# A change to a kernel

A Trainium2 kernel in raw Bass. Each change is traced through the code before it is run; then its result is given, and at the end why.

## The inputs

From the reference program:

~~~python
kernel_name = 'mk_seq_preln_d1_jaxref_r8_f91847'
_drawn_inputs = setup_inputs
def setup_inputs(seed: int=0):
    np.random.seed(seed)
    _w = jnp.asarray
    def _L0_attn_setup():
        import jax, jax.numpy as jnp
        import numpy as np
        H = 8
        LN_EPS = 1e-05
        key = jax.random.key(seed)
        ks = jax.random.split(key, 4)
        B, S, D = (4, 256, 128)
        x = jax.random.normal(ks[0], (B, S, D), dtype=jnp.float32)
        sc = 1.0 / np.sqrt(D)
        Wq = jax.random.normal(ks[1], (D, D), dtype=jnp.float32) * sc
        Wk = jax.random.normal(ks[2], (D, D), dtype=jnp.float32) * sc
        Wv = jax.random.normal(ks[3], (D, D * H), dtype=jnp.float32) * sc
        return {'x': x, 'Wq': Wq, 'bq': jnp.zeros((D,), jnp.float32), 'Wk': Wk, 'bk': jnp.zeros((D,), jnp.float32), 'Wv': Wv, 'bv': jnp.zeros((D * H,), jnp.float32), 'gamma': jnp.ones((D,), jnp.float32), 'beta': jnp.zeros((D,), jnp.float32)}
    _L0_attn_in = _L0_attn_setup()
    def _L0_ffn_setup():
        import jax, jax.numpy as jnp
        import numpy as np
        E = 8
        TOP_K = 2
        D = 128
        DFF = 4 * D
        key = jax.random.key(seed)
        ks = jax.random.split(key, 6)
        b, s = (4, 128)
        x = jax.random.normal(ks[0], (b, s, D), dtype=jnp.float32)
        centroids = jax.random.normal(ks[1], (E, D), dtype=jnp.float32)
        W1 = jax.random.normal(ks[2], (E, D, DFF), dtype=jnp.float32) * (1.0 / np.sqrt(D))
        b1 = jax.random.normal(ks[3], (E, DFF), dtype=jnp.float32) * 0.01
        W2 = jax.random.normal(ks[4], (E, DFF, D), dtype=jnp.float32) * (1.0 / np.sqrt(DFF))
        b2 = jax.random.normal(ks[5], (E, D), dtype=jnp.float32) * 0.01
        return {'x': x, 'centroids': centroids, 'W1': W1, 'b1': b1, 'W2': W2, 'b2': b2}
    _L0_ffn_in = _L0_ffn_setup()
    _d = {'L0_attn_x': _L0_attn_in['x'], 'L0_attn_Wq': _L0_attn_in['Wq'], 'L0_attn_bq': _L0_attn_in['bq'], 'L0_attn_Wk': _L0_attn_in['Wk'], 'L0_attn_bk': _L0_attn_in['bk'], 'L0_attn_Wv': _L0_attn_in['Wv'], 'L0_attn_bv': _L0_attn_in['bv'], 'L0_attn_gamma': _L0_attn_in['gamma'], 'L0_attn_beta': _L0_attn_in['beta'], 'L0_ffn_centroids': _L0_ffn_in['centroids'], 'L0_ffn_W1': _L0_ffn_in['W1'], 'L0_ffn_b1': _L0_ffn_in['b1'], 'L0_ffn_W2': _L0_ffn_in['W2'], 'L0_ffn_b2': _L0_ffn_in['b2']}
    _x0 = _d['L0_attn_x']
    _d['L0_attn_x'] = jax.random.normal(jax.random.fold_in(jax.random.key(seed), 1), (32, 256, 128), dtype=_x0.dtype)
    del _x0
    return _d
def setup_inputs(seed=0):
    import zlib
    import numpy as np
    out = dict(_drawn_inputs(seed))
    spreads = {'L0_attn_bq': (0.0, 0.1),
     'L0_attn_bk': (0.0, 0.8),
     'L0_attn_bv': (0.0, 0.1),
     'L0_attn_gamma': (1.0, 0.2),
     'L0_attn_beta': (0.0, 0.1)}
    factors = {'L0_ffn_b1': 8.0, 'L0_ffn_b2': 8.0}
    for name, (base, spread) in spreads.items():
        noise = np.random.default_rng([zlib.crc32(name.encode()), seed]).standard_normal(out[name].shape)
        drawn = base * np.exp(spread * noise) if base else spread * noise
        out[name] = jnp.asarray(drawn.astype(out[name].dtype))
    for name, factor in factors.items():
        out[name] = (out[name] * factor).astype(out[name].dtype)
    return out
~~~

## The kernel

This version passes the check below. Parts that the changes do not touch are left out, as marked.

~~~python
from contextlib import ExitStack
import concourse.bass as bass
from concourse import mybir
ALU = mybir.AluOpType
ACT = mybir.ActivationFunctionType
AX = mybir.AxisListType
F32 = mybir.dt.float32
F32R = mybir.dt.float32r
BF16 = mybir.dt.bfloat16
I32 = mybir.dt.int32
U32 = mybir.dt.uint32
P = 128
B, S, D = 32, 256, 128
H = 8
DK = D // H
EPS = 1e-5
TILES = B * S // P
RING = 4
M_ROW = 96
E = 8
DFF = 4 * D
FC = DFF // P
TOP_K = 2
SLOTS = 512
ROWS = B * S
REGION = ROWS + SLOTS
FFN_TILES = (ROWS * TOP_K + E * (SLOTS - 1)) // SLOTS
EARLY_PAIRS = 11
EARLY_TILES = (EARLY_PAIRS * 512 * TOP_K - E * (SLOTS - 1)) // SLOTS
LATE_TILES = FFN_TILES - EARLY_TILES
FIRST_LATE = min(EARLY_TILES, 13)
WIDTH = D + 2
def build(nc, x_in, Wq, bq, Wk, bk, Wv, bv, gamma, beta, cent, W1, b1, W2, b2, out):
    with ExitStack() as ctx:
        def sb(name, shape, dt=F32):
            return ctx.enter_context(nc.sbuf_tensor(name, shape, dt))
        def sem(name):
            return ctx.enter_context(nc.semaphore(name))
# ... lines 39 to 96 left out
        before = sb("before", [P, P], BF16)
# ... lines 98 to 117 left out
        passed = sb("passed", [P, FFN_TILES, E])
        passed_end = sb("passed_end", [P, FFN_TILES, E])
        tile_e = sb("tile_e", [P, FFN_TILES])
        tile_start = sb("tile_start", [P, FFN_TILES])
        tile_k = sb("tile_k", [P, FFN_TILES])
        tile_row = sb("tile_row", [P, FFN_TILES])
        table = sb("table", [P, FFN_TILES, 2], I32)
        pad_start = sb("pad_start", [P, E], I32)
        pad_rows = sb("pad_rows", [P, SLOTS // P, WIDTH])
        slots = nc.dram_tensor("slots", (E * REGION + SLOTS, WIDTH), F32).ap()
        comb = nc.dram_tensor("comb", (P, TILES, TOP_K, D), F32).ap()
        w_split = nc.dram_tensor("w_split", (E, P, 2, 2, DFF), F32).ap()
        w_lo = sb("w_lo", [P, 2, DFF], F32R)
        b_all = sb("b_all", [P, E, FC + 1])
        b_cur = [sb(f"b_cur{n}", [P, FC + 1]) for n in range(4)]
        tick = [sb(f"tick{n}", [P, 1]) for n in range(3)]
        gate_row = [sb(f"gate_row{n}", [P, SLOTS // P, 2]) for n in range(4)]
        ps_max = [ctx.enter_context(nc.psum_tensor(f"ps_max{n}", [P, 2, S], F32)) for n in range(2)]
        ps_st = [ctx.enter_context(nc.psum_tensor(f"ps_st{n}", [P, 2, S], F32)) for n in range(2)]
        ps_av = ctx.enter_context(nc.psum_tensor("ps_av", [P, 2, S], F32))
        ps_proj = ctx.enter_context(nc.psum_tensor("ps_proj", [P, 512], F32))
        ps_mv = ctx.enter_context(nc.psum_tensor("ps_mv", [P, 512], F32))
        ps_route = ctx.enter_context(nc.psum_tensor("ps_route", [P, 512], F32))
        norm_loaded, qk_loaded, v_loaded = sem("norm_loaded"), sem("qk_loaded"), sem("v_loaded")
        qk_ready, wv_ready = sem("qk_ready"), sem("wv_ready")
        const_ready, dve_const = sem("const_ready"), sem("dve_const")
        q_rest_ready, k_rest_ready = sem("q_rest_ready"), sem("k_rest_ready")
        v_rest_ready = sem("v_rest_ready")
        x_loaded = [sem(f"x_loaded{n}") for n in range(2)]
        bn_ready = sem("bn_ready")
        mv_ready = sem("mv_ready")
# ... lines 149 to 165 left out
        exp_done = sem("exp_done")
        av_done = sem("av_done")
        att_ready = sem("att_ready")
        rden_ready = sem("rden_ready")
# ... lines 170 to 172 left out
        b_loaded = sem("b_loaded")
        tabling, early_ready, late_ready = sem("tabling"), sem("early_ready"), sem("late_ready")
        padded = sem("padded")
        y_loaded = [sem(f"y_loaded{n}") for n in range(4)]
        w1_loaded = [sem(f"w1_loaded{n}") for n in range(2)]
        w2_loaded = [sem(f"w2_loaded{n}") for n in range(2)]
        raw1_loaded, raw2_loaded = sem("raw1_loaded"), sem("raw2_loaded")
        w1_hi_ready, w1_lo_ready, w1_saved = sem("w1_hi_ready"), sem("w1_lo_ready"), sem("w1_saved")
        w2_hi_ready, w2_lo_ready, w2_saved = sem("w2_hi_ready"), sem("w2_lo_ready"), sem("w2_saved")
        comb_loaded = [sem(f"comb_loaded{n}") for n in range(4)]
        pair_summed, summed = sem("pair_summed"), sem("summed")
        b_placed = [sem(f"b_placed{n}") for n in range(4)]
        yT2_psum, y_hi_ready, y_lo_ready = sem("yT2_psum"), sem("y_hi_ready"), sem("y_lo_ready")
        h_psum, h_f32_ready, h_hi_ready, h_lo_ready = sem("h_psum"), sem("h_f32_ready"), sem("h_hi_ready"), sem("h_lo_ready")
        o_psum, oT_ready, o_tok_psum, res_ready = sem("o_psum"), sem("oT_ready"), sem("o_tok_psum"), sem("res_ready")
        added = [sem(f"added{n}") for n in range(4)]
        ticked, added_ticked = sem("ticked"), sem("added_ticked")
        gate_row_ready = sem("gate_row_ready")
        cent_loaded = sem("cent_loaded")
        centT_psum, centT_ready = sem("centT_psum"), sem("centT_ready")
        iota_ready = sem("iota_ready")
        floats_ready = sem("floats_ready")
        route_const = sem("route_const")
        bn2_ready, mv2_ready = sem("bn2_ready"), sem("mv2_ready")
        var2_ready, rstd2_ready = sem("var2_ready"), sem("rstd2_ready")
        y_ready, y_copied = sem("y_ready"), sem("y_copied")
        yT_psum, yT_ready = sem("yT_psum"), sem("yT_ready")
        logits_ready, expn_ready = sem("logits_ready"), sem("expn_ready")
        gating = sem("gating")
        picked_ready = sem("picked_ready")
        rank_ready = sem("rank_ready")
        filled, slots_known = sem("filled"), sem("slots_known")
        scattered = [[sem(f"scattered{n}_{k}") for k in range(TOP_K)] for n in range(2)]
        GATING = 11
        def wait(eng, s, value):
            if not isinstance(value, int) or value > 0:
                eng.wait_ge(s, value)
        class Period:
            def __init__(self, i, r):
                self.i, self.r, self.fixed = i, r, isinstance(i, int)
                self.odd = r % 2 == 1
            def batch(self, lag):
                o = self.r - lag
                b = self.i * 4 + o
                if self.fixed and not 0 <= b < B:
                    return None
                return b, self.i + o // 4, o % 4
            def pair(self, lead):
                o = self.r + lead
                assert o % 2 == 0
                n = self.i * 2 + o // 2
                if self.fixed and not 0 <= n < B // 2:
                    return None
                return n, (o // 2) % 2
            def expert(self, lag):
                e = self.i - lag
                return None if self.fixed and not 0 <= e < E else e
        def same_parity(t, lead):
            return t.i + (t.r + lead) // 4
        def periods(eng, body, end=35):
            for j in range(-4, 12):
                body(Period(j // 4, j % 4))
            with eng.Fori(3, 6) as i:
                for r in range(4):
                    body(Period(i, r))
            for j in range(24, end):
                body(Period(j // 4, j % 4))
        def cols(t, first, count):
            pattern = "p h t s -> p (h t s)" if len(t.shape) == 4 else "p h s -> p (h s)"
            return t[:].rearrange(pattern)[:, first * 512:(first + count) * 512]
        w_raw = Wv_raw[:].rearrange("p (w f) -> p w f", w=2)
# ... lines 244 to 264 left out
        class Step:
            def __init__(self, i, r):
                self.i, self.r, self.fixed = i, r, isinstance(i, int)
                step = 4 * i + r if self.fixed else FFN_TILES
                self.first, self.start = step == -1, step == 0
                self.early = self.round(35 + step, 35)
                self.drain = self.round(34 + step, 35)
                self.last = self.round(34, 34) if step in (-1, 0) else None
            def round(self, j, first):
                return Period(j // 4, j % 4) if first <= j <= 40 else None
            def tile(self, lead):
                o = self.r + lead
                n = self.i * 4 + o
                if self.fixed and not 0 <= n < FFN_TILES:
                    return None
                return n, self.i + o // 4, o % 4
        def steps(eng, body):
            last = (FFN_TILES - 3) // 4
            for t in range(-2, 12):
                body(Step(t // 4, t % 4))
            with eng.Fori(3, last) as i:
                for r in range(4):
                    body(Step(i, r))
            for t in range(4 * last, FFN_TILES + 2):
                body(Step(t // 4, t % 4))
        def since(n, back):
            return not isinstance(n, int) or n >= back
        def loads(i, r, ring):
            return 16 * (i + 1) if ring == 4 else 16 * (i * 2 + r // 2 + 1)
        def tile_of(n, c):
            return X1[:, bass.ds(n * 4 + c, 1), :].rearrange("p o d -> p (o d)")
        block = ctx.enter_context(nc.Block())
        @block.sync
        def _(sp):
            xt = x_in.rearrange("b (c p) d -> p (b c) d", p=P)
            out_t = out.rearrange("b (c p) d -> p (b c) d", p=P)
            def load_x(n, par):
                sp.dma_start(X1[:, bass.ds(n * 4, 4), :], xt[:, bass.ds(n * 4, 4), :]).then_inc(x_loaded[par], 16)
            def save_split(e, which, saved):
                for part, src in enumerate((w_hi, w_lo[:])):
                    sp.dma_start(w_split[bass.ds(e, 1), :, which, part, :].rearrange("e p f -> p (e f)"),
                                 src[:, which, :].bitcast(F32)).then_inc(saved, 16)
# ... lines 307 to 317 left out
            def expert_of(n):
                return sp.value_load(table[0:1, bass.ds(n, 1), 1:2].rearrange("p a b -> p (a b)"), min_val=0, max_val=E - 1)
            def split_of(e, which):
                return w_split[bass.ds(e, 1), :, which, :, :].rearrange("e p v f -> p (e v f)")
            def load_w1(n, r):
                e = expert_of(n)
                if since(n, 2):
                    sp.wait_ge(h_psum, 4 * (n - 1))
                sp.dma_start(w1_buf[r % 2].bitcast(F32), split_of(e, 0)).then_inc(w1_loaded[r % 2], 16)
            def load_y(n, i, r):
                row = sp.value_load(table[0:1, bass.ds(n, 1), 0:1].rearrange("p a b -> p (a b)"), min_val=0, max_val=E * REGION)
                if not since(n, 1):
                    for m in range(2):
                        for k in range(TOP_K):
                            sp.wait_ge(scattered[m][k], 64 * ((EARLY_PAIRS + 1 - m) // 2))
                    sp.wait_ge(av_done, 62)
                if not since(n, FIRST_LATE + 1) and n == FIRST_LATE:
                    sp.wait_ge(padded, 16 * (E + 1))
                    for m in range(2):
                        for k in range(TOP_K):
                            sp.wait_ge(scattered[m][k], 64 * B // 4)
                if since(n, 4):
                    sp.wait_ge(yT2_psum, n - 3)
                    sp.wait_ge(gate_row_ready, n - 3)
                sp.dma_start(y_tile[r], slots[bass.ds(row, SLOTS), :].rearrange("(c p) w -> p c w", p=P)).then_inc(y_loaded[r], 16)
            def pad(e):
                start = sp.value_load(pad_start[0:1, e:e + 1], min_val=e * REGION, max_val=e * REGION + ROWS)
                sp.dma_start(slots[bass.ds(start, SLOTS), :].rearrange("(c p) w -> p c w", p=P),
                             pad_rows[:]).then_inc(padded, 16)
            def body(t):
                if t.fixed and t.i == 1 and t.r == 0:
                    sp.wait_ge(route_const, 7)
                    sp.dma_start(slots.rearrange("(c p) w -> p c w", p=P)[:, E * REGION // P:, :], pad_rows[:]).then_inc(padded, 16)
                if not t.odd:
                    p = t.pair(6)
                    if p and not (t.fixed and p[0] < 2):
                        wait(sp, bn_ready, 4 * (p[0] - 1))
                        load_x(*p)
                nb = t.batch(-1)
                if nb:
                    b, bi, slot = nb
                    n = bi * 2 + slot // 2
                    par = (slot // 2) % 2
                    wait(sp, q_lo_ready, n + 1)
                    if t.fixed and b < RING:
                        sp.wait_ge(q_rest_ready, b + 1)
                        sp.wait_ge(k_rest_ready, b + 1)
                    wait(sp, st_ready, 8 * b - 24)
                    half = slice((slot % 2) * S, (slot % 2) * S + S)
                    def place(stack, part, src):
                        sp.dma_start(stack[slot][part:part + 4 * DK:4, :, :].rearrange("p h s -> p (h s)").bitcast(F32),
                                     src[par][:, half].bitcast(F32)).then_inc(stack_placed[slot], 16)
                    for part, qs in enumerate((q_hi, q_lo, q_hi)):
                        place(q_stack, part, qs)
                    wait(sp, k_hi_ready, n + 1)
                    for part in range(2):
                        place(k_stack, part, k_hi)
                    wait(sp, k_lo_ready, n + 1)
                    place(k_stack, 2, k_lo)
                if t.r == 0 and t.expert(0) is not None:
                    if t.fixed and t.i == 0:
                        sp.wait_ge(wv_ready, 2)
                    wait(sp, w1_lo_ready, t.i)
                    sp.dma_start(w_raw[:, 0, :], W1[bass.ds(t.i, 1)].rearrange("e d f -> d (e f)")).then_inc(raw1_loaded, 16)
                if t.r == 1 and t.expert(1) is not None:
                    wait(sp, w2_lo_ready, t.i)
                    save_split(t.i - 1, 1, w2_saved)
                if t.r == 2 and t.expert(0) is not None:
                    wait(sp, w2_lo_ready, t.i)
                    sp.dma_start(w_raw[:, 1, :], W2[bass.ds(t.i, 1)].rearrange("e (p f) d -> p (e f d)", p=P)).then_inc(raw2_loaded, 16)
                if t.r == 3 and t.expert(0) is not None:
                    wait(sp, w1_lo_ready, t.i + 1)
                    save_split(t.i, 0, w1_saved)
# ... lines 391 to 394 left out
            periods(sp, body)
            sp.wait_ge(early_ready, 1)
            sp.wait_ge(w1_saved, 32 * E)
            sp.wait_ge(st_ready, 8 * 29)
            load_w1(0, 0)
            def load(t):
                step = t.i * 4 + t.r
                if t.tile(2):
                    load_y(*t.tile(2))
                if t.tile(1):
                    n, i, r = t.tile(1)
                    e = expert_of(n)
                    if since(n, 4):
                        sp.wait_ge(oT_ready, n - 3)
                    elif not since(n, 1):
                        sp.wait_ge(b_loaded, 32)
                    sp.dma_start(b_cur[r][:], b_all[:, bass.ds(e, 1), :].rearrange("p a b -> p (a b)")).then_inc(b_placed[r], 16)
                if t.tile(2) and since(t.tile(2)[0], 1):
                    load_w1(t.tile(2)[0], t.r + 2)
                if t.tile(1):
                    if since(n, 2):
                        sp.wait_ge(o_psum, n - 1)
                    elif not since(n, 1):
                        sp.wait_ge(w2_saved, 32 * E)
                        sp.wait_ge(st_ready, 8 * 30)
                    sp.dma_start(w2_buf[r % 2].bitcast(F32), split_of(e, 1)).then_inc(w2_loaded[r % 2], 16)
                if t.fixed and 7 <= step <= 10:
                    if step == 7:
                        sp.wait_ge(late_ready, 1)
                    for e in range(2 * step - 14, 2 * step - 12):
                        pad(e)
# ... lines 426 to 434 left out
        def _(pool):
            pool.memset(minus_half[:], -0.5).then_inc(const_ready, 1)
            pool.memset(ident[:], 0.0).then_inc(const_ready, 1)
            pool.wait_ge(const_ready, 2)
            pool.affine_select(out=ident[:], in_=ident[:], compare_op=ALU.not_equal, fill=1.0, base=0,
                               pattern=[[-1, P]], channel_multiplier=1).then_inc(const_ready, 1)
            def set_stack(n):
                pool.memset(k_stack[n][:].bitcast(F32), 1.0).then_inc(k_rest_ready, 1)
            def set_v_and_route():
                for n in range(2):
                    pool.memset(v_aug[n][:], 1.0).then_inc(v_rest_ready, 1)
                pool.iota(expert_i[:], pattern=[[1, E]], base=0, channel_multiplier=0).then_inc(iota_ready, 1)
                pool.iota(region_i[:], pattern=[[REGION, E]], base=0, channel_multiplier=0).then_inc(iota_ready, 1)
                pool.iota(token_i[:], pattern=[[TOP_K, 4]], base=0, channel_multiplier=TOP_K * TILES).then_inc(iota_ready, 1)
                pool.iota(tile_i[:], pattern=[[1, FFN_TILES]], base=0, channel_multiplier=0).then_inc(iota_ready, 1)
                pool.memset(ones_bf[:], 1.0).then_inc(route_const, 1)
                pool.memset(ones_e[:], 1.0).then_inc(route_const, 1)
                pool.memset(picked[:], 0.0).then_inc(route_const, 1)
                pool.memset(pad_rows[:], 0.0).then_inc(route_const, 1)
                pool.memset(tick[0][:], 0.0).then_inc(route_const, 1)
                pool.wait_ge(route_const, 5)
                pool.affine_select(out=before[:], in_=ones_bf[:], compare_op=ALU.is_gt, fill=0.0, base=0,
                                   pattern=[[1, P]], channel_multiplier=-1).then_inc(route_const, 1)
                pool.memset(pad_rows[:, :, D + 1].bitcast(I32), 2 * TOP_K * ROWS).then_inc(route_const, 1)
            def by_part(w, which):
                return w[:, which, :].rearrange("p (f u) -> p f u", f=FC)
            def raw_by_part(which):
                pattern = "p (u f) -> p f u" if which == 0 else "p (f u) -> p f u"
                return w_raw[:, which, :].rearrange(pattern, f=FC)
            def split_hi(which):
                ones = ones_e[:, 0:1].unsqueeze(2).to_broadcast([P, FC, P])
                return pool.tensor_tensor(by_part(w_hi, which), raw_by_part(which), ones, ALU.mult)
            def split_lo(which):
                return pool.tensor_tensor(by_part(w_lo, which), raw_by_part(which), by_part(w_hi, which).bitcast(F32), ALU.subtract)
            def body(t):
                ln1 = None if t.odd else t.pair(4)
                ln2 = t.pair(-5) if t.odd else None
                if ln1:
                    wait(pool, var_ready, ln1[0] + 1)
                    wait(pool, z_ready, ln1[0])
                    pool.tensor_tensor(rstd[:], var_e[:], minus_half[:], ALU.pow).then_inc(rstd_ready, 1)
                    wait(pool, rstd_ready, ln1[0] + 1)
                    pool.tensor_tensor(shift[:], neg_mean[:], rstd[:], ALU.mult).then_inc(shift_ready, 1)
                k, pr = (0, t.pair(-9)) if t.odd else (1, t.pair(-10))
                nb = t.batch(3)
                step = 4 * t.i + t.r - 35 if t.fixed else -1
                def scatter(first, last):
                    if not pr:
                        return
                    n, par_s = pr
                    if first == 0:
                        wait(pool, slots_known, n + 1)
                        if nb:
                            wait(pool, av_done, 2 * nb[0] + 2)
                        if step >= 2:
                            pool.wait_ge(h_psum, 4 * step)
                        wait(pool, ticked, 2 * n + k)
                        pool.tensor_tensor(tick[1][:], tick[0][:], tick[0][:], ALU.add).then_inc(ticked, 1)
                    for c in range(first, last):
                        if c == 2 and step >= 1:
                            pool.wait_ge(h_psum, 4 * step + 1)
                        pool.indirect_dma_start(slots, bass.IndirectOffsetOnAxis(slot_idx[par_s][:, k, c:c + 1], 0),
                                                y_row[par_s][k][:, c, :], None).then_inc(scattered[par_s][k], 16)
                scatter(0, 1)
                if nb:
                    b, bi, slot = nb
                    par = slot % 2
                    wait(pool, rden_ready, b + 1)
                    pool.tensor_tensor(att_n[par][:], att[par][:, :, :, 0:DK],
                                       rden[par][:].unsqueeze(3).to_broadcast([P, 2, 8, DK]),
                                       ALU.mult).then_inc(att_n_ready, 1)
                scatter(1, 2)
                if nb:
                    wait(pool, att_n_ready, b + 1)
                    xs = X1[:, bass.ds(b * 2, 2), :]
# ... lines 510 to 517 left out
                if ln2:
                    wait(pool, rstd2_ready, ln2[0] + 1)
                    pool.tensor_tensor(shift2[:], neg_mean2[:], rstd2[:], ALU.mult).then_inc(shift2_ready, 1)
                if t.r == 1 and t.expert(0) is not None:
                    wait(pool, w1_saved, 32 * t.i)
                    wait(pool, raw1_loaded, 16 * (t.i + 1))
                    split_hi(0).then_inc(w1_hi_ready, 1)
                if t.r == 2 and t.expert(0) is not None:
                    wait(pool, w1_hi_ready, t.i + 1)
                    split_lo(0).then_inc(w1_lo_ready, 1)
                if t.r == 3 and t.expert(0) is not None:
                    wait(pool, w2_saved, 32 * t.i)
                    wait(pool, raw2_loaded, 16 * (t.i + 1))
                    split_hi(1).then_inc(w2_hi_ready, 1)
                if t.r == 0 and t.expert(1) is not None:
                    wait(pool, w2_hi_ready, t.i)
                    split_lo(1).then_inc(w2_lo_ready, 1)
                if t.fixed and t.i == -1:
                    if t.r == 0:
                        for n in range(RING):
                            set_stack(n)
                    if t.r == RING - 1:
                        set_v_and_route()
            periods(pool, body)
            comb_rows = comb.rearrange("p c k d -> (p c k) d")
            last_row = pool.to_reg(TOP_K * ROWS - 1)
            def combine(t):
                if t.early:
                    body(t.early)
                if t.tile(-2):
                    n, i, r = t.tile(-2)
                    pool.wait_ge(res_ready, n + 1)
                    pool.wait_ge(gate_row_ready, n + 1)
                    if since(n, 1):
                        pool.wait_ge(added_ticked, n)
                    pool.tensor_tensor(tick[2][:], tick[0][:], tick[0][:], ALU.add).then_inc(added_ticked, 1)
                    for c in range(SLOTS // P):
                        if t.early and c % 2 == 0:
                            pool.wait_ge(h_psum, 4 * (n + 2) + 2 + c // 2)
                        if not t.early and c > 0 and not (t.fixed and n + 3 >= FFN_TILES):
                            products = 4 * (n + 3) + c if t.fixed else pool.to_reg(4 * (n + 3) + c)
                            pool.wait_ge(late_ready, 1)
                            pool.wait_ge(h_psum, products)
                        pool.indirect_dma_start(
                            comb_rows, bass.IndirectOffsetOnAxis(gate_row[r][:, c, 1:2].bitcast(I32), 0),
                            res[r][:, c * P:(c + 1) * P], None, bounds_check=last_row,
                            oob_is_err=False).then_inc(added[r], 16)
            steps(pool, combine)
        @block.scalar
        def _(act):
            act.wait_ge(centT_psum, 1)
            act.activation(centT[:], ps_route[:, 0:E], ACT.Copy).then_inc(centT_ready, 1)
            act.wait_ge(qk_loaded, 4 * 16)
            act.activation(Wq_p[:].rearrange("p (d h) -> p d h", h=H),
                           Wq_raw[:].rearrange("p (h d) -> p d h", h=H), ACT.Copy).then_inc(qk_ready, 1)
            act.activation(Wk_p[:].rearrange("p (d h) -> p d h", h=H),
                           Wk_raw[:].rearrange("p (h d) -> p d h", h=H), ACT.Copy).then_inc(qk_ready, 1)
            act.wait_ge(norm_loaded, 2 * 16)
            def exps(t, h):
                nb = t.batch(2)
                if nb:
                    b, bi, slot = nb
                    if h == 0:
                        wait(act, av_done, 2 * b - 2)
                    wait(act, st_ready, 8 * b + h + 1)
                    act.activation(probs[slot % 2][:, h, :, :], ps_st[h % 2][:], ACT.Exp,
                                   scale=DK ** -0.5).then_inc(exp_done, 1)
            def body(t, units=range(H)):
                prep = t.pair(3) if t.odd else None
                prep_k = None if t.odd else t.pair(2)
                ry = None if t.odd else t.pair(-6)
                rl = t.pair(-7) if t.odd else None
                for h in units:
                    exps(t, h)
# ... lines 592 to 601 left out
                    if h in (1, 2) and ry:
                        ny, py = ry
                        if h == 1:
                            wait(act, shift2_ready, ny + 1)
                            if not (t.fixed and ny < 2):
                                act.wait_ge(scattered[py][0], 64 * same_parity(t, -6))
                        for c in range(2 * h - 2, 2 * h):
# ... lines 609 to 617 left out
                    if h == 1 and t.batch(1):
                        b, bi, slot = t.batch(1)
                        wait(act, maxT_ready, b + 1)
                        if not (t.fixed and b < 2):
                            o = slot - 2
                            act.wait_ge(m_placed[o % 4], 16 * (bi + o // 4 + 1))
# ... lines 624 to 640 left out
                    if h == 5 and prep:
                        n, par = prep
                        wait(act, q_proj, n + 1)
                        if not (t.fixed and n < 2):
                            for o in (t.r + 3 - 4, t.r + 3 - 3):
                                act.wait_ge(stack_placed[o % 4], 96 * (t.i + o // 4 + 1))
# ... lines 647 to 651 left out
                    if h == 6 and rl:
                        nl, pl = rl
                        wait(act, y_ready, nl + 1)
                        if not (t.fixed and nl < 2):
                            act.wait_ge(scattered[pl][1], 64 * same_parity(t, -7))
                        act.activation(y_row[pl][1][:, :, 0:D], y_row[pl][0][:, :, 0:D], ACT.Copy).then_inc(y_copied, 1)
            periods(act, body, 34)
            def hidden(t, f):
                if t.tile(0):
                    n, i, r = t.tile(0)
# ... lines 662 to 664 left out
                    act.wait_ge(h_psum, 4 * n + f + 1)
                    if not (t.fixed and 4 * n + f < 2):
                        act.wait_ge(h_lo_ready, 4 * n + f - 1)
                    act.activation(h_f32[f % 2], ps_h[f], ACT.Gelu, bias=b_cur[r][:, f:f + 1]).then_inc(h_f32_ready, 1)
                    if f == 0 and since(n, 2):
                        act.wait_ge(o_psum, n - 1)
                    act.activation(h_hi[par][f], ps_h[f], ACT.Gelu, bias=b_cur[r][:, f:f + 1]).then_inc(h_hi_ready, 1)
            def body_b(t):
# ... lines 673 to 675 left out
                if t.tile(1):
                    n, i, r = t.tile(1)
# ... lines 678 to 694 left out
        def _(pe):
            pe.wait_ge(const_ready, 3)
            pe.wait_ge(cent_loaded, 16)
            pe.transpose(ps_route[:, 0:E], cent_raw[:], ident[0:E, 0:E]).then_inc(centT_psum, 1)
            def max_unit(t, k):
                nb = t.batch(0)
                if nb:
                    b, bi, slot = nb
                    if k == 0:
                        pe.wait_ge(stack_placed[slot], 96 * (bi + 1))
# ... lines 705 to 711 left out
            def st_unit(t, h):
                nb = t.batch(2)
                if nb:
                    b, bi, slot = nb
                    if h == 0:
                        pe.wait_ge(m_placed[slot], 16 * (bi + 1))
                    wait(pe, exp_done, 8 * b + h - 1)
                    for tc in range(2):
                        last = pe.matmul(ps_st[h % 2][:, tc, :], k_stack[slot][:, h, tc * P:(tc + 1) * P],
                                         q_stack[slot][:, h, :], start=True, stop=True)
                    last.then_inc(st_ready, 1)
            def av(t, lag, g):
                nb = t.batch(lag)
                if nb:
                    b, bi, slot = nb
                    n = bi * 2 + slot // 2
                    if g == 0:
# ... lines 729 to 733 left out
                    for tc in range(2):
                        for j in range(4):
                            h = 4 * g + j
                            last = pe.matmul(ps_av[32 * j:32 * j + 32, g, :],
                                             v_aug[(slot // 2) % 2][:, 2 * (slot % 2) + tc, h, :],
                                             probs[slot % 2][:, h, tc, :], start=(tc == 0), stop=(tc == 1),
                                             tile_position=(0, 32 * j))
                    last.then_inc(av_done, 1)
            def body(t, units=range(8)):
                prep = t.pair(3) if t.odd else None
                prep_k = None if t.odd else t.pair(2)
                prep_v = None if t.odd else t.pair(0)
                rank_n = None if t.odd else t.pair(-8)
                route = None if t.odd else t.pair(-6)
                logits_n = t.pair(-7) if t.odd else None
                for k in units:
                    max_unit(t, k)
                    st_unit(t, k)
                    if k == 1 and t.batch(1):
                        b, bi, slot = t.batch(1)
                        wait(pe, smax_reduced, 8 * b + 8)
                        wait(pe, neg_maxT_ready, b)
                        if t.odd and t.pair(-1):
                            wait(pe, v_ready, t.pair(-1)[0] + 1)
                        for sc in range(2):
                            last = pe.transpose(ps_mv[0:H, sc * P:(sc + 1) * P], row_max[slot % 2][:, sc, :], ident[:])
                        last.then_inc(maxT_ready, 1)
                    if k == 2 and prep_k:
                        n, par = prep_k
                        wait(pe, q_hi_ready, n + 1)
                        wait(pe, q_lo_ready, n + 1)
                        pe.matmul(ps_proj[:], Wk_p[:], xnT[par][:], start=True, stop=True).then_inc(k_proj, 1)
                    if k == 2 and rank_n:
                        if t.fixed and rank_n[0] == 0:
                            pe.wait_ge(route_const, 7)
                        wait(pe, picked_ready, rank_n[0] + 1)
                        if t.fixed and rank_n[0] == B // 2 - 1:
                            pe.wait_ge(res_ready, 2)
                        rank = ps_route[:, 0:5 * E]
                        pe.matmul(rank, before[:], picked[:].rearrange("p c e -> p (c e)"), start=True, stop=False)
                        for c in range(4):
                            last = pe.matmul(rank[:, (c + 1) * E:5 * E], ones_bf[:],
                                             picked[:, c:c + 1, :].to_broadcast([P, 4 - c, E]),
                                             start=False, stop=(c == 3))
                        last.then_inc(rank_ready, 1)
                    if k == 3 and prep:
                        n, par = prep
                        wait(pe, z_ready, n + 1)
                        wait(pe, k_hi_ready, n)
                        wait(pe, k_lo_ready, n)
# ... lines 784 to 792 left out
                    if k == 5 and route:
                        ny, py = route
                        wait(pe, y_ready, ny + 1)
                        if t.fixed and ny == B // 2 - 1:
                            pe.wait_ge(res_ready, 1)
                        elif rank_n:
                            wait(pe, filled, rank_n[0] + 1)
# ... lines 800 to 830 left out
            def three(o, w_hi, w_lo, x_hi, x_lo, start, stop):
                pe.matmul(o, w_hi, x_hi, start=start, stop=False)
                pe.matmul(o, w_lo, x_hi, start=False, stop=False)
                return pe.matmul(o, w_hi, x_lo, start=False, stop=stop)
            def body_b(t):
                for f in range(FC):
                    part = slice(f * P, (f + 1) * P)
                    if t.tile(0):
                        n, i, r = t.tile(0)
                        par = r % 2
                        if f == 0:
                            pe.wait_ge(w1_loaded[par], loads(i, r, 2))
                            pe.wait_ge(y_lo_ready, n + 1)
                        if f == 3 and not since(n, 1):
                            pe.wait_ge(att_ready, B)
                        if since(n, 1):
                            pe.wait_ge(h_hi_ready, 4 * (n - 1) + f + 1)
                        three(ps_h[f], w1_hi[par][:, part], w1_lo[par][:, part], y_hi[par], y_lo[par],
                              True, True).then_inc(h_psum, 1)
                    if t.tile(-1):
                        n, i, r = t.tile(-1)
                        par = r % 2
                        if f == 0:
                            pe.wait_ge(w2_loaded[par], loads(i, r, 2))
                            if since(n, 2):
                                pe.wait_ge(oT_ready, n - 1)
                        pe.wait_ge(h_lo_ready, 4 * n + f + 1)
# ... lines 858 to 869 left out
                    if f == 1 and t.tile(-2):
                        n, i, r = t.tile(-2)
                        pe.wait_ge(oT_ready, n + 1)
                        if since(n, 1):
                            pe.wait_ge(res_ready, n)
                        if t.fixed and n == 0:
                            pe.wait_ge(filled, B // 2 - 1)
# ... lines 877 to 883 left out
                    if f == 0 and t.tile(1):
                        n, i, r = t.tile(1)
                        pe.wait_ge(y_loaded[r], loads(i, r, 4))
                        if since(n, 1):
                            pe.wait_ge(y_lo_ready, n)
                        for c in range(SLOTS // P):
# ... lines 890 to 893 left out
        def _(dve):
# ... lines 895 to 899 left out
            def set_up(r):
                for n in (1, 2) if r == 1 else (3,):
                    dve.memset(q_stack[n][:].bitcast(F32), 0.0).then_inc(q_rest_ready, 1)
                if r == 3:
                    dve.wait_ge(v_loaded, 2 * 16)
                    dve.tensor_reduce(Wv_s[:], Wv_raw[:].rearrange("p (n g) -> p n g", g=8), AX.X, ALU.add).then_inc(wv_ready, 1)
                    dve.tensor_reduce(bv_s[:], bv_raw[:].rearrange("p (n g) -> p n g", g=8), AX.X, ALU.add).then_inc(wv_ready, 1)
            def reduce_unit(t, k):
                nb = t.batch(0)
                if nb:
                    b, bi, slot = nb
                    if k == 0:
                        wait(dve, maxT_ready, b - 1)
                    sc, hp = k // 4, k % 4
                    wait(dve, smax_ready, 8 * b + k + 1)
                    dve.tensor_reduce(row_max[slot % 2][:, sc, 2 * hp:2 * hp + 2], ps_max[k % 2][:], AX.X,
                                      ALU.max).then_inc(smax_reduced, 1)
            def proj_lo(n, par, bias, hi, lo, hi_ready, lo_ready):
                wait(dve, hi_ready, n + 1)
                dve.scalar_tensor_tensor(out=lo[par][:], in0=ps_proj[:], scalar=bias[:, 0:1], in1=hi[par][:].bitcast(F32),
                                         op0=ALU.add, op1=ALU.subtract).then_inc(lo_ready, 1)
            def own(n, count):
                wait(dve, gating, GATING * n + count)
            def step(ins):
                ins.then_inc(gating, 1)
            def over_e(a):
                return a[:].unsqueeze(2).to_broadcast([P, 4, E])
# ... lines 927 to 947 left out
            def place(k, n, par, t):
# ... lines 949 to 975 left out
                if k == 6:
# ... lines 977 to 980 left out
                    for c in range(TOP_K):
                        last = dve.tensor_reduce(slot_idx[par][:, c, :], slot_sel[c][:], AX.X, ALU.max)
                    last.then_inc(slots_known, 1)
            def body(t, units=range(8)):
                ln1 = None if t.odd else t.pair(4)
# ... lines 986 to 991 left out
                for k in units:
# ... lines 993 to 1011 left out
                    if k == 4 and t.batch(3):
                        b, bi, slot = t.batch(3)
                        par = slot % 2
                        wait(dve, av_done, 2 * b + 2)
                        wait(dve, x1_ready, b - 1)
                        dve.transpose(att[par][:].rearrange("p g m d -> p (g m) d"),
# ... lines 1018 to 1055 left out
                    if k == 6 and prep_v:
                        n, par = prep_v
                        wait(dve, v_proj, n + 1)
                        wait(dve, av_done, 4 * n - 4)
                        dve.tensor_tensor(v_aug[par][:, :, :, 0:DK],
                                          ps_mv[:].rearrange("p (c h d) -> p c h d", c=4, h=H),
# ... lines 1062 to 1068 left out
            def make(ins):
                made[0] += 1
                ins.then_inc(tabling, 1)
                dve.wait_ge(tabling, made[0])
            def made_all():
                wait(dve, tabling, made[0])
            def made_by(ins):
                made[0] += 1
                ins.then_inc(tabling, 1)
            def over_tiles(a, count):
                return a[:].unsqueeze(1).to_broadcast([P, count, E])
            def over_experts(first, count):
                return tile_n[:, first:first + count].unsqueeze(2).to_broadcast([P, count, E])
            def count_tiles(rounding):
                make(dve.tensor_tensor(total[:], fill[:], region[:], ALU.subtract))
                make(dve.tensor_scalar(tiles_i[:, 0, :], total[:], float(rounding), None, ALU.add))
                make(dve.tensor_scalar(tiles_i[:, 1, :], tiles_i[:, 0, :], SLOTS.bit_length() - 1, None, ALU.arith_shift_right))
                make(dve.tensor_copy(tiles_f[:], tiles_i[:, 1, :]))
            def early_table(part):
# ... lines 1088 to 1120 left out
                if part == 14:
                    dve.tensor_tensor(done[:], done[:], tiles_f[:], ALU.min).then_inc(early_ready, 1)
            def late_table(part):
                n, count = EARLY_TILES, LATE_TILES
                if part == 0:
                    dve.wait_ge(filled, B // 2)
                    dve.wait_ge(early_ready, 1)
                    count_tiles(SLOTS - 1)
                    make(dve.tensor_tensor(tiles_f[:], tiles_f[:], done[:], ALU.subtract))
# ... lines 1130 to 1142 left out
                if part == 2:
# ... lines 1144 to 1148 left out
                    make(dve.tensor_scalar(table[:, n:n + count, 1], tile_e[:, 0:count], float(E - 1), None, ALU.min))
                    dve.tensor_copy(pad_start[:], fill[:]).then_inc(late_ready, 1)
            periods(dve, body)
            def lo_part(lo, x, hi, s):
                dve.tensor_tensor(lo, x, hi.bitcast(F32), ALU.subtract).then_inc(s, 1)
            def hidden_lo(t, f):
                if t.tile(0):
                    n, i, r = t.tile(0)
                    dve.wait_ge(h_hi_ready, 4 * n + f + 1)
                    lo_part(h_lo[r % 2][f], h_f32[f % 2], h_hi[r % 2][f], h_lo_ready)
            def body_b(t):
                if t.drain:
                    body(t.drain, range(1, 2))
                if t.tile(-2):
                    n, i, r = t.tile(-2)
# ... lines 1164 to 1168 left out
                if t.tile(1):
                    n, i, r = t.tile(1)
# ... lines 1171 to 1175 left out
                if t.tile(-2):
                    n, i, r = t.tile(-2)
# ... lines 1178 to 1180 left out
                    dve.tensor_tensor(res[r].rearrange("p (c d) -> p c d", d=D),
                                      ps_t.rearrange("p (c d) -> p c d", d=D),
                                      gate_row[r][:, :, 0:1].to_broadcast([P, SLOTS // P, D]),
                                      ALU.mult).then_inc(res_ready, 1)
                hidden_lo(t, 2)
                if t.drain:
# ... lines 1187 to 1189 left out
                if t.tile(-1):
                    n, i, r = t.tile(-1)
# ... lines 1192 to 1194 left out
                    dve.tensor_copy(gate_row[r][:, :, 0], y_tile[r][:, :, D])
                    dve.tensor_copy(gate_row[r][:, :, 1].bitcast(I32), y_tile[r][:, :, D + 1].bitcast(I32)).then_inc(gate_row_ready, 1)
                hidden_lo(t, 3)
                if t.fixed and t.i == 1 and t.r < 3:
# ... lines 1199 to 1207 left out
_INS = ['L0_attn_x', 'L0_attn_Wq', 'L0_attn_bq', 'L0_attn_Wk', 'L0_attn_bk', 'L0_attn_Wv', 'L0_attn_bv', 'L0_attn_gamma', 'L0_attn_beta',
        'L0_ffn_centroids', 'L0_ffn_W1', 'L0_ffn_b1', 'L0_ffn_W2', 'L0_ffn_b2']
def kernel(**inputs):
# ... lines 1211 to 1216 left out
    for name in _INS:
        a = _np.ascontiguousarray(inputs[name])
        arrays[f"in_{name}_dram"] = a
        args.append(nc.dram_tensor(f"in_{name}_dram", a.shape, _mybir.dt.from_np(a.dtype), kind="ExternalInput").ap())
    args.append(nc.dram_tensor("out_0_dram", (B, S, D), F32, kind="ExternalOutput").ap())
# ... lines 1222 to 1225 left out
~~~

## The check

Each version is built for the chip and then run in the instruction-level simulator with its race detector on. The run must end, and the outputs must be finite and agree with the reference within bounds. A version can fail by a data race, a semaphore race, a deadlock, NaN or inf, wrong values, a read of memory that it has not written, or a refusal by the build. The simulator fills memory that was never written with NaN and refuses most reads of bytes that still belong to an earlier tile. The race detector takes semaphore waits and drains, with what follows from them, as order. Queue order serves between TensorE's matmuls and transposes, except in the row-tile case below; on another engine it does not order a compute instruction's write after an earlier compute instruction's read, whatever the distance. It also counts as data races, when nothing orders them, two engines on one PSUM bank and 32-partition quadrant, reads included; two matmuls from different row tiles of one tiling mode into one bank and quadrant; and two Pool instructions in which different Q7 cores both read or both write the same 16 partitions, the cores being counted from each operand's start partition. A wait on an engine's compute instruction covers its earlier compute instructions. Most reads of SBUF or PSUM bytes last written under another tensor's name are refused, padding included.

## Change 1, to the kernel above

~~~diff
--- before.py
+++ after.py
@@ -130,7 +130,6 @@
         w_lo = sb("w_lo", [P, 2, DFF], F32R)
         b_all = sb("b_all", [P, E, FC + 1])
         b_cur = [sb(f"b_cur{n}", [P, FC + 1]) for n in range(4)]
-        tick = [sb(f"tick{n}", [P, 1]) for n in range(3)]
         gate_row = [sb(f"gate_row{n}", [P, SLOTS // P, 2]) for n in range(4)]
         ps_max = [ctx.enter_context(nc.psum_tensor(f"ps_max{n}", [P, 2, S], F32)) for n in range(2)]
         ps_st = [ctx.enter_context(nc.psum_tensor(f"ps_st{n}", [P, 2, S], F32)) for n in range(2)]
@@ -186,7 +185,6 @@
         h_psum, h_f32_ready, h_hi_ready, h_lo_ready = sem("h_psum"), sem("h_f32_ready"), sem("h_hi_ready"), sem("h_lo_ready")
         o_psum, oT_ready, o_tok_psum, res_ready = sem("o_psum"), sem("oT_ready"), sem("o_tok_psum"), sem("res_ready")
         added = [sem(f"added{n}") for n in range(4)]
-        ticked, added_ticked = sem("ticked"), sem("added_ticked")
         gate_row_ready = sem("gate_row_ready")
         cent_loaded = sem("cent_loaded")
         centT_psum, centT_ready = sem("centT_psum"), sem("centT_ready")
@@ -346,7 +344,7 @@
                              pad_rows[:]).then_inc(padded, 16)
             def body(t):
                 if t.fixed and t.i == 1 and t.r == 0:
-                    sp.wait_ge(route_const, 7)
+                    sp.wait_ge(route_const, 6)
                     sp.dma_start(slots.rearrange("(c p) w -> p c w", p=P)[:, E * REGION // P:, :], pad_rows[:]).then_inc(padded, 16)
                 if not t.odd:
                     p = t.pair(6)
@@ -451,8 +449,7 @@
                 pool.memset(ones_e[:], 1.0).then_inc(route_const, 1)
                 pool.memset(picked[:], 0.0).then_inc(route_const, 1)
                 pool.memset(pad_rows[:], 0.0).then_inc(route_const, 1)
-                pool.memset(tick[0][:], 0.0).then_inc(route_const, 1)
-                pool.wait_ge(route_const, 5)
+                pool.wait_ge(route_const, 4)
                 pool.affine_select(out=before[:], in_=ones_bf[:], compare_op=ALU.is_gt, fill=0.0, base=0,
                                    pattern=[[1, P]], channel_multiplier=-1).then_inc(route_const, 1)
                 pool.memset(pad_rows[:, :, D + 1].bitcast(I32), 2 * TOP_K * ROWS).then_inc(route_const, 1)
@@ -483,13 +480,14 @@
                         return
                     n, par_s = pr
                     if first == 0:
-                        wait(pool, slots_known, n + 1)
+                        known = n + 1 if t.fixed else pool.to_reg(n + 1)
+                        groups = 0 if not nb else 2 * nb[0] + 2 if t.fixed else pool.to_reg(2 * nb[0] + 2)
+                        pool.wait_ge(const_ready, 3)
+                        pool.wait_ge(slots_known, known)
                         if nb:
-                            wait(pool, av_done, 2 * nb[0] + 2)
+                            pool.wait_ge(av_done, groups)
                         if step >= 2:
                             pool.wait_ge(h_psum, 4 * step)
-                        wait(pool, ticked, 2 * n + k)
-                        pool.tensor_tensor(tick[1][:], tick[0][:], tick[0][:], ALU.add).then_inc(ticked, 1)
                     for c in range(first, last):
                         if c == 2 and step >= 1:
                             pool.wait_ge(h_psum, 4 * step + 1)
@@ -546,17 +544,16 @@
                     body(t.early)
                 if t.tile(-2):
                     n, i, r = t.tile(-2)
-                    pool.wait_ge(res_ready, n + 1)
-                    pool.wait_ge(gate_row_ready, n + 1)
-                    if since(n, 1):
-                        pool.wait_ge(added_ticked, n)
-                    pool.tensor_tensor(tick[2][:], tick[0][:], tick[0][:], ALU.add).then_inc(added_ticked, 1)
+                    done_tiles = n + 1 if t.fixed else pool.to_reg(n + 1)
+                    pool.wait_ge(const_ready, 3)
+                    pool.wait_ge(res_ready, done_tiles)
+                    pool.wait_ge(gate_row_ready, done_tiles)
                     for c in range(SLOTS // P):
                         if t.early and c % 2 == 0:
                             pool.wait_ge(h_psum, 4 * (n + 2) + 2 + c // 2)
                         if not t.early and c > 0 and not (t.fixed and n + 3 >= FFN_TILES):
                             products = 4 * (n + 3) + c if t.fixed else pool.to_reg(4 * (n + 3) + c)
-                            pool.wait_ge(late_ready, 1)
+                            pool.wait_ge(early_ready, 1)
                             pool.wait_ge(h_psum, products)
                         pool.indirect_dma_start(
                             comb_rows, bass.IndirectOffsetOnAxis(gate_row[r][:, c, 1:2].bitcast(I32), 0),
@@ -765,7 +762,7 @@
                         pe.matmul(ps_proj[:], Wk_p[:], xnT[par][:], start=True, stop=True).then_inc(k_proj, 1)
                     if k == 2 and rank_n:
                         if t.fixed and rank_n[0] == 0:
-                            pe.wait_ge(route_const, 7)
+                            pe.wait_ge(route_const, 6)
                         wait(pe, picked_ready, rank_n[0] + 1)
                         if t.fixed and rank_n[0] == B // 2 - 1:
                             pe.wait_ge(res_ready, 2)
~~~

### Trace

1. The hunks, in order.
 - (a) The `tick` tensors, three `[P, 1]` SBUF buffers, are removed.
 - (b) Semaphores `ticked` and `added_ticked` are removed.
 - (c) SP waits for `route_const` 6 instead of 7 before the first `pad_rows` store.
 - (d) Pool loses `memset(tick[0])`, and its inner wait drops from 5 to 4.
 - (e) In `scatter`, the wait values are computed first (`known`, `groups`). Then come waits on `const_ready`, `slots_known` and `av_done`; the tick instruction and its wait go.
 - (f) In `combine`, `done_tiles` is computed, then `const_ready`, `res_ready` and `gate_row_ready` are waited on; the tick instruction and its wait go. The later wait on `late_ready` becomes one on `early_ready`.
 - (g) PE waits for `route_const` 6 at `rank_n[0] == 0`.

2. Hunks (a) and (b): is a removed name still used? The printed uses of `tick[0]`, `tick[1]`, `tick[2]`, `ticked` and `added_ticked` are the setup memset, `scatter` and `combine`, and each is removed. No printed line keeps one. Partly omitted functions cannot be searched. No new buffer is allocated, so space only shrinks.

3. Hunks (c), (d) and (g): the count of `route_const`. After the change the increments are `ones_bf` 1, `ones_e` 2, `picked` 3, first `pad_rows` memset 4, `before` 5, and the `pad_rows[:, :, D + 1]` memset 6. The total is 6, so SP and PE can both pass. Before, the tick memset made it 7, which agrees with the old constant.

4. Does the inner wait at 4 cover what follows it? All increments come from Pool. Until `wait_ge(route_const, 4)` passes, only the four memsets have been issued, so 4 means all four are complete. `affine_select` reads `ones_bf`, covered. The second `pad_rows` memset overwrites one column of the first, also covered. `before` and that column touch different buffers, so their mutual order does not matter. SP at 6 has both writes of `pad_rows`, and PE at 6 has `before`, `ones_bf` and the cleared `picked`. A wait for 6 is met only by all six increments. These waits close. Any wait on this semaphore in an omitted line is not visible.

5. Hunk (e): can the new `const_ready` wait hang? Pool's own opening lines increment it three times: `minus_half`, `ident`, then the `affine_select`. PE also waits for 3. Nothing printed clears it. By the first scatter at period 9 it is already 3, so the wait costs time only.

6. The values of `known`. Odd periods use `pair(-9)` and k = 0; even ones use `pair(-10)` and k = 1. At j=9, n=0 and known=1. At j=10, n=0 and known=1 again. In the Fori with i=3, r=1, n=2*3-4=2, so j=13 waits for 3; with r=0, j=12, n=2*3-5=1 and the value is 2. The last, j=40, gives n=15 and known 16, the number of pairs. These equal the old arguments `n + 1`. Since `pr` is tested before the computation, `n` always exists.

7. The values of `groups`. With `nb` present it is `2 * nb[0] + 2`: at j=9, b=6 and 14; at j=13, b=10 and 22; at j=34, b=31 and 64. From j=35 `batch(3)` is None, `groups` is 0 and its wait is skipped by `if nb`. In the loop `nb` is always a tuple, so the expression is defined. Values match the old waits; `av_done` gets 2 per batch, 64 in all.

8. Is a register an acceptable wait value? `products` is already made by `pool.to_reg(...)` and passed to `pool.wait_ge` in the loop of `combine`. The new registers use the same form, each being computed immediately before the waits that consume it in that trip, so no stale value from an earlier trip is used. The loop adds two per period in `body` and one per step in `combine`, beside three existing products per step. Nothing printed states a register limit that this crosses.

9. Did the tick instruction carry order that the DMA needs? The first `indirect_dma_start` reads `slot_idx[par_s]` and `y_row[par_s][k]`. DVE's last reduction increments `slots_known`. The new wait stands on Pool before that DMA. The Trainium skill's DMA page says semaphore waits happen on the issuing sequencer before dispatch, so the wait governs the DMA without a carrier instruction. DMAs c=1 to 3 are issued later on that sequencer, after the same waits. The tick's own increment was never awaited by the DMA it preceded; only the next tick waited on it.

10. Did `wait(pool, ticked, 2 * n + k)` incidentally order other Pool instructions? It covered Pool work before the preceding tick, so each Pool-to-Pool reuse needs another closure. `rstd` and `shift` are rewritten after `z_ready` n. PE takes normalised data on `z_ready`, and the shift wait on `rstd_ready` orders the pair. Splits: `split_lo` waits for the high-part semaphore, and the next `split_hi(0)` waits for `w1_saved` 32*e, whose stores SP issues after `w1_lo_ready`; the second weight goes the same way through `w2_saved`. These close without ticks.

11. `att_n[par]` is read by the X1 addition for batch b and rewritten for b+2. The rewrite waits for `rden_ready` b+3. DVE waits for `x1_ready` (b+2)-1 = b+1 before transposing batch b+2's attention, so batch b's addition is complete before that batch's reciprocals if those follow the transpose; the Pool product reads `att` under `rden_ready` alone, which requires that order. The lines that form `rden` and those around `rstd2` are left out. The `shift2` pair itself keeps its visible wait on `rstd2_ready`.

12. Hunk (f): `done_tiles` is n+1, used for both `res_ready` and `gate_row_ready`. At n=0 it is 1; in the loop it follows the register; at the last tile it equals `FFN_TILES`. The first DMA reads `gate_row[r]` and `res[r]`, which DVE completes with exactly these increments. In the removed block, `added_ticked` guarded only `tick[2]`, plus earlier Pool work; `combine` has no other compute instruction except through early `body`, checked above. Reuse of `res` is tracked by `added`, still incremented by each DMA.

13. Can `early_ready` in place of `late_ready` lose a needed edge or hang? `early_ready` is incremented once by DVE at part 14, and SP waits for it before `load_w1(0, 0)`, so it is met before any FFN tile exists. The following `h_psum >= products` is unchanged. The DMA's data and offsets come from `res` and `gate_row`, not from `pad_start` or `table`. SP's own wait on `late_ready` before `pad`, which reads `pad_start`, remains. A weaker wait cannot add a cycle.

14. Weighing: no printed count, operand or DMA source is left uncovered. The riskiest access is the first indirect DMA of `scatter`, now without the tick before it; `pool.wait_ge(slots_known, known)` closes it. What remains uncertain is Pool reuse in omitted lines that the tick wait may have covered. The forecast is a pass.

Verdict before the run: it passes the check (chance of passing: 83 in 100).

### Result

The version passed the check.

## Why change 1 passed

A near version deadlocked:

~~~text
DeadlockException: Deadlock detected!
simulate(): machine quiescent with 19 timeline(s) still parked — deadlock:
  core 0 I-132: parked on SemWait { wait: SyncWait { sync_type: semaphore, id: 201, ant_name: Some("route_const"), wait_mode: sem_ge_imm, wait_value: Some(7), wait_reg: None }, receive_overhead_ns: 0 }
  core 0 I-1836: parked on SemWait { wait: SyncWait { sync_type: semaphore, id: 145, ant_name: Some("rden_ready"), wait_mode: sem_ge_imm, wait_value: Some(3), wait_reg: None }, receive_overhead_ns: 35 }
[cut]
~~~

From that version to this one:

~~~diff
--- before.py
+++ after.py
@@ -345,5 +345,5 @@
             def body(t):
                 if t.fixed and t.i == 1 and t.r == 0:
-                    sp.wait_ge(route_const, 7)
+                    sp.wait_ge(route_const, 6)
                     sp.dma_start(slots.rearrange("(c p) w -> p c w", p=P)[:, E * REGION // P:, :], pad_rows[:]).then_inc(padded, 16)
                 if not t.odd:
@@ -763,5 +763,5 @@
                     if k == 2 and rank_n:
                         if t.fixed and rank_n[0] == 0:
-                            pe.wait_ge(route_const, 7)
+                            pe.wait_ge(route_const, 6)
                         wait(pe, picked_ready, rank_n[0] + 1)
                         if t.fixed and rank_n[0] == B // 2 - 1:
~~~

After the `tick[0]` memset goes, `route_const` has six printed increments, all from Pool: `ones_bf`, `ones_e`, `picked`, the first `pad_rows` memset, the `before` select and the `pad_rows[:, :, D + 1]` memset. Both consumers now ask for that total: SP and PE each have `wait_ge(route_const, 6)`. Six needs every increment, so both `pad_rows` writes precede SP's store, and `before`, `ones_bf` and the cleared `picked` precede PE's first rank product.

The near version kept 7 in these two waits. Its message shows I-132 parked on `route_const` with `wait_value: Some(7)`, a value that six increments never reach. I-132 is likely the SP wait at `t.i == 1 and t.r == 0`, since PE's stands four periods later; the message names no engine. I-1836, parked on `rden_ready` 3, fits Pool's `wait(pool, rden_ready, b + 1)` at b=2 in period 5, likely starved downstream.

The easiest other break was the first indirect DMA without the tick. `pool.wait_ge(slots_known, known)` and, in `combine`, the waits on `res_ready` and `gate_row_ready` still stand before it, with the same values as before; how `slots_known` also covers ACT's writes of `y_row` lies in left-out lines. The rule, that a semaphore wait is held on the issuing sequencer before dispatch, comes from the Trainium skill's DMA page.

The trace in hindsight. The forecast was right. Step 3 decided it: its count of six matches both lowered waits, and the near version's parked wait on 7 confirms that the seventh increment is gone. Steps 6, 7 and 9 close the scatter waits and their numbers recount correctly. Step 11 rested on left-out lines for `rden`, as it says, and for the X1 addition, whose left-out lines it does not name; step 2 could not search omitted functions, and step 13's single `early_ready` increment is as far as printed lines show. The pass settles, for the simulator, the doubt about Pool reuse that the removed ticks might have covered, and about register wait values; nothing about the chip is shown.

To carry over. When a change removes an instruction that increments a shared setup semaphore, recount the increments and check every consumer's threshold on every engine; then check that each DMA the removed instruction preceded still has its producers' waits on the issuing engine.
